# A change to a kernel

A Trainium2 kernel in raw Bass. Each change is traced through the code before it is run; then its result is given, and at the end why.

## The inputs

From the reference program:

~~~python
kernel_name = 'mk_adaln_d1_jaxref_r8_0735a8'
_drawn_inputs = setup_inputs
def setup_inputs(seed: int=0):
    np.random.seed(seed)
    _w = jnp.asarray
    def _L0_attn_setup():
        import jax, jax.numpy as jnp
        import numpy as np
        B, T, D = (4, 512, 128)
        def _ssm(v, A, C):
            decay = jax.nn.sigmoid(A)
            vT = jnp.swapaxes(v, 0, 1)
            def step(h, vt):
                h = decay * h + vt
                return (h, h)
            h0 = jnp.zeros(vT.shape[1:], dtype=v.dtype)
            _, hs = jax.lax.scan(step, h0, vT)
            return jnp.swapaxes(hs, 0, 1) * C
        key = jax.random.key(seed)
        ks = jax.random.split(key, 7)
        s_in = 1.0 / np.sqrt(D)
        return {'x': jax.random.normal(ks[0], (B, T, D), dtype=jnp.float32), 'W_in': jax.random.uniform(ks[1], (D, 2 * D), jnp.float32, -s_in, s_in), 'b_in': jax.random.uniform(ks[2], (2 * D,), jnp.float32, -s_in, s_in), 'A': jax.random.normal(ks[3], (D,), dtype=jnp.float32), 'C': jax.random.normal(ks[4], (D,), dtype=jnp.float32), 'W_out': jax.random.uniform(ks[5], (D, D), jnp.float32, -s_in, s_in), 'b_out': jax.random.uniform(ks[6], (D,), jnp.float32, -s_in, s_in)}
    _L0_attn_in = _L0_attn_setup()
    def _L0_ffn_setup():
        import jax, jax.numpy as jnp
        import numpy as np
        THRESHOLD = 0.1
        key = jax.random.key(seed)
        k1, k2, k3 = jax.random.split(key, 3)
        B, S, D, E = (4, 512, 128, 8)
        inputs = jax.random.normal(k1, (B, S, D), dtype=jnp.float32)
        gate_w = jax.random.normal(k2, (D, E), dtype=jnp.float32) * 0.02
        gate_b = jnp.zeros((E,), dtype=jnp.float32)
        expert_w = jax.random.normal(k3, (E, D, D), dtype=jnp.float32) * 0.02
        expert_b = jnp.zeros((E, D), dtype=jnp.float32)
        return {'inputs': inputs, 'gate_w': gate_w, 'gate_b': gate_b, 'expert_w': expert_w, 'expert_b': expert_b}
    _L0_ffn_in = _L0_ffn_setup()
    _L0_c = _w((lambda *s: np.random.randn(*s).astype(np.float32) * 0.05)(8, 128))
    _L0_wmod = _w((lambda *s: np.random.randn(*s).astype(np.float32) * 0.05)(128, 6 * 128) * 128 ** (-0.5))
    _d = {'L0_attn_x': _L0_attn_in['x'], 'L0_attn_W_in': _L0_attn_in['W_in'], 'L0_attn_b_in': _L0_attn_in['b_in'], 'L0_attn_A': _L0_attn_in['A'], 'L0_attn_C': _L0_attn_in['C'], 'L0_attn_W_out': _L0_attn_in['W_out'], 'L0_attn_b_out': _L0_attn_in['b_out'], 'L0_ffn_gate_w': _L0_ffn_in['gate_w'], 'L0_ffn_gate_b': _L0_ffn_in['gate_b'], 'L0_ffn_expert_w': _L0_ffn_in['expert_w'], 'L0_ffn_expert_b': _L0_ffn_in['expert_b'], 'L0_c': _L0_c, 'L0_wmod': _L0_wmod}
    _x0 = _d['L0_attn_x']
    _d['L0_attn_x'] = jax.random.normal(jax.random.fold_in(jax.random.key(seed), 1), (8, 1024, 128), dtype=_x0.dtype)
    del _x0
    return _d
def setup_inputs(seed=0):
    import zlib
    import numpy as np
    out = dict(_drawn_inputs(seed))
    spreads = {'L0_ffn_gate_b': (0.0, 0.8), 'L0_ffn_expert_b': (0.0, 0.777)}
    factors = {'L0_attn_b_in': 3.692, 'L0_attn_b_out': 4.289, 'L0_ffn_gate_w': 4.616}
    for name, (base, spread) in spreads.items():
        noise = np.random.default_rng([zlib.crc32(name.encode()), seed]).standard_normal(out[name].shape)
        drawn = base * np.exp(spread * noise) if base else spread * noise
        out[name] = jnp.asarray(drawn.astype(out[name].dtype))
    for name, factor in factors.items():
        out[name] = (out[name] * factor).astype(out[name].dtype)
    return out
~~~

## The kernel

This version passes the check below. Parts that the changes do not touch are left out, as marked.

~~~python
from contextlib import ExitStack
import concourse.bass as bass
from concourse import mybir
I32 = mybir.dt.int32
F32 = mybir.dt.float32
F32R = mybir.dt.float32r
BF16 = mybir.dt.bfloat16
ALU = mybir.AluOpType
ACT = mybir.ActivationFunctionType
AX = mybir.AxisListType
P = 128
TILES = 4
GROUP = TILES * P
LN_EPS = 1e-5
THRESHOLD = 0.1
GATE_FLOOR = 0.25
RSQRT_SEED = float(0x5F1FFFF9)
RSQRT_C, RSQRT_D = 0.703952253, 2.38924456
LAST_SCALE = 0.375
SLOTS = 4
RING = 4
HALVES = 8
DVE_HALF = 7
PART = 32
def adaln_kernel(nc, x_d, w_in_d, b_in_d, a_d, c_skip_d, w_out_d, b_out_d, gate_w_d, gate_b_d,
                 expert_w_d, expert_b_d, cond_d, wmod_d, out_d):
    batches, seq, d = x_d.shape
    experts = gate_w_d.shape[1]
    groups = batches * seq // GROUP
    per_batch = seq // GROUP
    assert d == P and experts == 8 and per_batch == 2 and groups % SLOTS == 0
    TE = TILES * experts
# ... lines 33 to 35 left out
    with ExitStack() as ctx:
        def sb(name, shape, dt=F32):
            return ctx.enter_context(nc.sbuf_tensor(name, shape, dt))
        def bank(name):
            return ctx.enter_context(nc.psum_tensor(name, [P, 512], F32))
        def sem(name):
            return ctx.enter_context(nc.semaphore(name))
# ... lines 43 to 49 left out
        gate_b = sb("gate_b", [1, TE])
# ... lines 51 to 73 left out
        b_v_parts = sb("b_v_parts", [PART + 1, P], F32R)
        ones = sb("ones", [PART + 1, GROUP], F32R)
        pick = sb("pick", [PART + batches, batches, P], F32R)
        g_parts = sb("g_parts", [PART + batches, 2 * P], F32R)
# ... lines 78 to 85 left out
        h1_t = sb("h1_t", [P, 2, GROUP])
        h2_t = sb("h2_t", [P, 2, GROUP])
        h2_hi = sb("h2_hi", [P, 2, GROUP], F32R)
        h2_lo = sb("h2_lo", [P, 2, GROUP], F32R)
# ... lines 90 to 101 left out
        l_max = sb("l_max", [P, TILES])
        l_sub = sb("l_sub", [P, TILES, experts])
        l_exp = sb("l_exp", [P, TILES, experts])
        l_sum = sb("l_sum", [P, TILES])
        keep = sb("keep", [P, TILES, experts])
        w_sum = sb("w_sum", [P, TILES])
        w_inv = sb("w_inv", [P, TILES])
        w_kept = sb("w_kept", [P, TILES, experts])
        wts = sb("wts", [P, 2, TILES, experts])
        w_parts = sb("w_parts", [P, 3, TE], F32R)
        w_parts_t = sb("w_parts_t", [3 * TE, 2, P], F32R)
        z = sb("z", [P, 2, TILES, experts, P])
        mix = sb("mix", [P, 2, TILES, P])
        mix_g = sb("mix_g", [P, 2, TILES, P])
        ring = [bank(f"ring{r}") for r in range(RING)]
        bank_a = bank("bank_a")
        bank_b = bank("bank_b")
        bank_v = bank("bank_v")
        bank_g = bank("bank_g")
# ... lines 121 to 151 left out
        x_ready = sem("x_ready")
        bn1_done = sem("bn1_done")
        bn2_done = sem("bn2_done")
        stats_done = sem("stats_done")
        root_step = sem("root_step")
        rstd_ready = sem("rstd_ready")
        xn1_ready = sem("xn1_ready")
        xn2_ready = sem("xn2_ready")
        xt_ready = sem("xt_ready")
        h1_ready = sem("h1_ready")
        v_ready = sem("v_ready")
        g_ready = sem("g_ready")
        scan_done = sem("scan_done")
        gate_done = sem("gate_done")
        y_ready = sem("y_ready")
        o_ready = sem("o_ready")
        x1_ready = sem("x1_ready")
        x1t_ready = sem("x1t_ready")
        h2_ready = sem("h2_ready")
        h2_split = sem("h2_split")
        logit_ready = sem("logit_ready")
        router_step = sem("router_step")
        sub_ready = sem("sub_ready")
        exp_ready = sem("exp_ready")
        w_ready = sem("w_ready")
        hi_part_ready = sem("hi_part_ready")
        wp_ready = sem("wp_ready")
        wt_ready = sem("wt_ready")
        wt_copied = sem("wt_copied")
        bias_ready = sem("bias_ready")
        e_ready = [sem(f"e_ready{r}") for r in range(RING)]
        e_used = [sem(f"e_used{r}") for r in range(RING)]
        pair_added = sem("pair_added")
        mix_step = sem("mix_step")
        mix_ready = sem("mix_ready")
        mixg_ready = sem("mixg_ready")
        out_ready = sem("out_ready")
# ... lines 189 to 193 left out
        def steps(eng, step, first, last):
            for s in range(first, first_looped):
                step(s, 0)
            with eng.Fori(0, looped // SLOTS) as i:
                for s in range(first_looped, first_looped + SLOTS):
                    step(s, i)
            for s in range(first_looped + looped, last + 1):
                step(s, 0)
        def wait_apart(eng, *waits):
            waits = [(semaphore, v if isinstance(v, int) else eng.to_reg(v)) for semaphore, v in waits]
            eng.wait_ge(ident_ready, 1)
            for semaphore, value in waits:
                eng.wait_ge(semaphore, value)
        def split_rows(ops, prep, src, dst, n):
            prep(ops.tensor_copy(dst[0:n, :], src))
            return ops.tensor_tensor(dst[PART:PART + n, :], src, dst[0:n, :].bitcast(F32), ALU.subtract)
        def split_rows_bf(ops, prep, src, rest, mid, dst, n):
            prep(ops.tensor_copy(dst[0:n, :], src))
            prep(ops.tensor_tensor(rest, src, dst[0:n, :], ALU.subtract))
            prep(ops.tensor_copy(dst[PART:PART + n, :], rest))
            prep(ops.tensor_copy(mid, dst[PART:PART + n, :]))
            prep(ops.tensor_tensor(rest, rest, mid, ALU.subtract))
            return ops.tensor_copy(dst[2 * PART:2 * PART + n, :], rest)
        def one_hot():
            return ident[0:batches, 0:batches].unsqueeze(2).to_broadcast([batches, batches, P])
        def tile(buf, slot, j):
            return buf[:, slot, j * P:(j + 1) * P]
        def by_tile(ap):
            return ap.rearrange("p (j n) -> p j n", j=TILES)
        def slot_of(buf, g):
            if isinstance(g, int):
                return by_tile(buf[:, g % SLOTS, :])
            return buf[:, bass.ds(g % SLOTS, 1), :].rearrange("p s (j n) -> p (s j) n", j=TILES)
        @block.sync
        def _(sp):
            def arrived(g):
                sp.wait_ge(x_loaded, 16 * (g + 1 - SLOTS))
                sp.sem_inc(x_ready, 1)
            def refill(g):
                wait_apart(sp, (x1_ready, g + 1))
                sp.dma_start(slot_of(x_in, g), x_g[g + SLOTS]).then_inc(x_loaded, 16)
                arrived(g + SLOTS)
            def store(g):
                wait_apart(sp, (out_ready, g + 1))
                sp.dma_start(out_g[g], slot_of(x1, g)).then_inc(out_sent, 16)
                sp.wait_ge(out_sent, 16 * (g + 1))
                sp.sem_inc(x1_free, 1)
            def first_load(g):
                sp.dma_start(slot_of(x_in, g), x_g[g]).then_inc(x_first[g], 16)
# ... lines 243 to 253 left out
            for g in range(SLOTS):
                sp.wait_ge(x_first[g], 16)
                sp.sem_inc(x_ready, 1)
                if g == 1:
                    sp.wait_ge(zeroed, 3)
                    for part in range(3):
                        for t in range(TILES):
                            r = part * TE + t * experts
                            sp.dma_start(expert_b[r:r + experts, t * P:(t + 1) * P],
                                         expert_b_d).then_inc(bias_in, 16)
            head = 3
# ... lines 265 to 276 left out
        def _(pool):
            made = [0]
            def prep(ins):
                made[0] += 1
                ins.then_inc(pool_prep_step, 1)
                pool.wait_ge(pool_prep_step, made[0])
# ... lines 283 to 290 left out
            for rows in (b_v_parts, g_parts):
                nc.gpsimd.memset(rows[:, :].bitcast(F32), 0.0)
            nc.gpsimd.memset(ones[:, :].bitcast(F32), 1.0).then_inc(zeroed, 1)
            pool.wait_ge(zeroed, 4)
            pool.wait_ge(b_v_in, 16)
            split_rows(nc.gpsimd, prep, b_v_row[:, :], b_v_parts, 1).then_inc(v_bias_ready, 1)
            pool.wait_ge(v_bias_ready, 1)
            def gab():
                pool.wait_ge(vectors_in, 16 * 5)
                pool.wait_ge(guarded, 1)
                prep(nc.gpsimd.tensor_tensor(gab_rows[:, :], g_rows[:, 0:P], b_out_row[:, :], ALU.mult))
                split_rows_bf(nc.gpsimd, prep, gab_rows[:, :], gab_rows[:, :], gab_mid[:, :], gab_parts,
                              batches).then_inc(gab_ready, 1)
                pool.wait_ge(gab_ready, 1)
            def norm(src, slot_src, dst, pair, col):
                for j in range(TILES):
                    last = nc.gpsimd.tensor_scalar(
                        tile(dst, pair % 2, j), tile(src, slot_src, j),
                        neg_mean[:, pair % 2, col + j:col + j + 1],
                        rstd[:, pair % 2, col + j:col + j + 1], ALU.add, ALU.mult)
                return last
            def fold(g, t, q):
                for k in (2 * t, 2 * t + 1):
                    pool.wait_ge(e_used[k % RING], 2 * g + k // RING + 1 + 2 * q)
                nc.gpsimd.tensor_tensor(z[:, g % 2, t, 0:4, :], z[:, g % 2, t, 0:4, :],
                                        z[:, g % 2, t, 4:8, :], ALU.add).then_inc(pair_added, 1)
            def weight_parts(g, q):
                w = wts[:, g % 2].rearrange("p j e -> p (j e)")
                if g >= 1:
                    wait_apart(pool, (w_ready, g + 1 + q), (wt_ready, g + q))
                else:
                    pool.wait_ge(w_ready, g + 1)
                nc.gpsimd.tensor_copy(w_parts[:, 0:3:2, :], w.unsqueeze(1).to_broadcast([P, 2, TE])) \
                    .then_inc(hi_part_ready, 1)
                wait_apart(pool, (hi_part_ready, g + 1 + q))
                nc.gpsimd.tensor_tensor(w_parts[:, 1, :], w, w_parts[:, 0, :].bitcast(F32),
                                        ALU.subtract).then_inc(wp_ready, 1)
            def norm2(g1, q):
                if g1 >= 2:
                    wait_apart(pool, (rstd_ready, g1 + 3 + q), (x1t_ready, g1 - 1 + q))
                else:
                    pool.wait_ge(rstd_ready, g1 + 3)
                norm(x1, g1 % SLOTS, xn2, g1, 0).then_inc(xn2_ready, 1)
            def times_gb(gt, q, b, tiles=TILES):
                wait_apart(pool, (mix_ready, gt + 2 + q))
                if gt == 0:
                    pool.wait_ge(gb_ready, 1)
                nc.gpsimd.tensor_tensor(
                    mix_g[:, gt % 2, 0:tiles, :], mix[:, gt % 2, 0:tiles, :],
                    gb_all[:, bass.ds(b, 1), :].to_broadcast([P, tiles, P]),
                    ALU.mult).then_inc(mixg_ready, 1)
            def add_pairs(g, *waits):
                for semaphore, value in waits:
                    pool.wait_ge(semaphore, value)
                nc.gpsimd.tensor_tensor(z[:, g % 2, 0:2, 0:2, :], z[:, g % 2, 0:2, 0:2, :],
                                        z[:, g % 2, 0:2, 2:4, :], ALU.add).then_inc(pair_added, 1)
            def step(s, i):
                q = SLOTS * i
                g1, g0, gt = s + 1, s, s - 1
                E, T = 0 <= g0 < groups, 0 <= gt < groups
# ... lines 351 to 354 left out
                if T:
                    fold(gt, 2, q)
                if 0 <= g1 + 2 < groups:
                    if g1 >= 0:
# ... lines 359 to 364 left out
                if T:
                    times_gb(gt, q, gt // per_batch + (SLOTS // per_batch) * i)
                if g1 == groups - 2:
                    norm2(groups - 1, 0)
# ... lines 369 to 376 left out
            def ending():
                a, b, c = groups - 3, groups - 2, groups - 1
                fold(a, 2, 0)
                weight_parts(b, 0)
                times_gb(a, 0, a // per_batch)
                fold(b, 1, 0)
                add_pairs(b, (e_used[1], 2 * b + 1), (pair_added, 4 * b + 1))
                weight_parts(c, 0)
                fold(c, 0, 0)
                times_gb(b, 0, b // per_batch)
                add_pairs(c, (pair_added, 4 * b + 3), (e_used[3], 2 * c + 1))
                pool.wait_ge(mixg_ready, b + 1)
                nc.gpsimd.tensor_tensor(x1[:, b % SLOTS, :], mix_g[:, b % 2].rearrange("p j n -> p (j n)"),
                                        x1[:, b % SLOTS, :], ALU.add).then_inc(out_ready, 1)
                times_gb(c, 0, c // per_batch, 2)
                pool.wait_ge(mixg_ready, c + 1)
                nc.gpsimd.tensor_tensor(x1[:, c % SLOTS, 0:2 * P],
                                        mix_g[:, c % 2, 0:2, :].rearrange("p j n -> p (j n)"),
                                        x1[:, c % SLOTS, 0:2 * P], ALU.add).then_inc(last_ready, 1)
# ... lines 396 to 398 left out
        def _(act):
            def column(v):
                return v.rearrange("(p o) -> p o", o=1)
            def row(v):
                return v.rearrange("(o n) -> o n", o=1)
            act.wait_ge(cond_in, 16)
            nc.scalar.activation(cond_tanh[:, :], cond[:, :], ACT.Tanh, scale=0.5).then_inc(tanh_ready, 1)
            act.wait_ge(silu_t_done, 1)
            nc.scalar.mul(silu_t[:, :], bank_a[:, 0:batches], 0.5).then_inc(silu_ready, 1)
            act.wait_ge(zeroed, 2)
            for part in range(2):
# ... lines 410 to 414 left out
            act.dma_start(b_out_row[:, :], row(b_out_d).to_broadcast([batches, P])).then_inc(vectors_in, 16)
            act.dma_start(gate_b[:, :].rearrange("o (j e) -> o j e", j=TILES),
                          row(gate_b_d).unsqueeze(1).to_broadcast([1, TILES, experts])).then_inc(vectors_in, 16)
            act.dma_start(gate_w[:, :], gate_w_d).then_inc(late_in, 16)
            for h in range(2):
# ... lines 420 to 422 left out
            act.wait_ge(vectors_in, 16 * 5)
            nc.scalar.activation(a_tanh[:, :], a_col[:, :], ACT.Tanh, scale=0.5)
            nc.scalar.mul(b_gate_half[:, :], b_gate[:, :], 0.5)
            nc.scalar.mul(c_half[:, :], c_col[:, :], 0.5).then_inc(tanh_ready, 1)
            def late_prep():
                act.wait_ge(late_in, 16 * 3)
                nc.scalar.copy(expert_w_hi[:, :], expert_w[:, :]).then_inc(hi_ready, 1)
                act.wait_ge(bias_in, 16 * 3 * TILES)
                nc.scalar.copy(expert_b_parts[:, :], expert_b[:, :]).then_inc(hi_ready, 1)
            def gb_copy():
                act.wait_ge(outw_ready, 1)
                for h in range(RING):
                    last = nc.scalar.copy(
                        gb_all[:, 2 * h:2 * h + 2, :],
                        ring[h][:, :].rearrange("p (b k n) -> p b k n", b=2, k=2)[:, :, 1, :])
                last.then_inc(gb_ready, 1)
            def mod(k, b):
                return mod_cols[:, k, bass.ds(b, 1)]
            def weigh(g0, k, q):
                r, t, h = k % RING, k // 2, k % 2
                act.wait_ge(e_ready[r], 2 * g0 + k // RING + 1 + 2 * q)
                for e in range(4 * h, 4 * h + 4):
                    last = nc.scalar.activation(
                        z[:, g0 % 2, t, e, :], ring[r][:, (e % 4) * P:(e % 4 + 1) * P], ACT.Copy,
                        scale=wts[:, g0 % 2, t, e:e + 1])
                last.then_inc(e_used[r], 1)
            def second_h(g1, q, b):
                if g1 >= 2:
                    wait_apart(act, (x1t_ready, g1 + 1 + q), (h2_split, g1 - 1 + q),
                               (e_ready[RING - 1], 2 * g1 - 2 + 2 * q))
                else:
                    act.wait_ge(x1t_ready, g1 + 1)
                nc.scalar.activation(h2_t[:, g1 % 2, :], bank_b[:, :], ACT.Identity,
                                     bias=mod(2, b), scale=mod(3, b))
                nc.scalar.activation(h2_hi[:, g1 % 2, :], bank_b[:, :], ACT.Identity,
                                     bias=mod(2, b), scale=mod(3, b)).then_inc(h2_ready, 1)
            def parts_out(g0, q):
                act.wait_ge(wt_ready, g0 + 1 + q)
                nc.scalar.copy(w_parts_t[:, g0 % 2, :], bank_g[0:3 * TE, 0:P]).then_inc(wt_copied, 1)
            def exponentials(g, q):
                act.wait_ge(sub_ready, g + 1 + q)
                nc.scalar.activation(l_exp[:, :, :], l_sub[:, :, :], ACT.Exp).then_inc(exp_ready, 1)
            def step(s, i):
                q = SLOTS * i
                g2, g1, g0, gt = s + 2, s + 1, s, s - 1
                bq = (SLOTS // per_batch) * i
                A, B, E, T = 0 <= g2 < groups, 0 <= g1 < groups, 0 <= g0 < groups, 0 <= gt < groups
                if s == -2:
                    late_prep()
                if T:
                    weigh(gt, 6, q)
                if A:
                    act.wait_ge(g_ready, g2 + 1 + q)
                    if g2 >= 2:
                        act.wait_ge(y_ready, g2 - 1 + q)
                    nc.scalar.activation(gate_th[:, g2 % 2, :], bank_g[:, :], ACT.Tanh,
                                         bias=b_gate_half[:, 0:1], scale=0.5).then_inc(gate_done, 1)
                if E:
                    act.wait_ge(w_ready, g0 + 1 + q)
                    weigh(g0, 0, q)
                if B:
                    second_h(g1, q, g1 // per_batch + bq)
                if E:
                    for k in range(1, 4):
                        weigh(g0, k, q)
                if 0 <= g2 + 1 < groups:
                    if g2 + 1 == 0:
                        act.wait_ge(mod_ready, 1)
                    if g2 >= 1:
                        wait_apart(act, (xt_ready, g2 + 2 + q), (g_ready, g2 + q))
                    else:
                        act.wait_ge(xt_ready, g2 + 2)
                    b = (g2 + 1) // per_batch + bq
                    nc.scalar.activation(h1_t[:, (g2 + 1) % 2, :], (bank_b if s == -2 else bank_a)[:, :],
                                         ACT.Identity,
                                         bias=mod(0, b), scale=mod(1, b)).then_inc(h1_ready, 1)
                if s == -2:
                    gb_copy()
                if E:
                    weigh(g0, 4, q)
                    weigh(g0, 5, q)
                    parts_out(g0, q)
                if B:
                    exponentials(g1, q)
            def ending():
                a, b, c = groups - 3, groups - 2, groups - 1
                weigh(a, 6, 0)
                second_h(c, 0, c // per_batch)
                act.wait_ge(w_ready, b + 1)
                weigh(b, 0, 0)
                weigh(b, 2, 0)
                exponentials(c, 0)
                weigh(b, 3, 0)
                parts_out(b, 0)
                weigh(b, 4, 0)
                weigh(b, 6, 0)
                act.wait_ge(w_ready, c + 1)
                weigh(c, 0, 0)
                weigh(c, 1, 0)
                weigh(c, 2, 0)
                parts_out(c, 0)
                weigh(c, 4, 0)
                weigh(c, 6, 0)
            steps(act, step, -3, groups - 3)
            ending()
        @block.vector
        def _(dve):
            vec = nc.vector
            made = [0]
            def prep(ins):
                made[0] += 1
                ins.then_inc(prep_step, 1)
                dve.wait_ge(prep_step, made[0])
            def picks():
                dve.wait_ge(zeroed, 1)
                for part in range(3):
                    last = vec.tensor_copy(pick_bf[PART * part:PART * part + batches, :, :], one_hot())
                last.then_inc(picks_ready, 1)
            def modulation():
                dve.wait_ge(mod_done, 1)
                for k, plus in ((0, 0.0), (1, 1.0), (2, 0.0), (3, 1.0)):
                    last = vec.tensor_scalar(mod_cols[:, k, :], bank_b[:, k * batches:(k + 1) * batches],
                                             plus, None, ALU.add)
                last.then_inc(mod_ready, 1)
# ... lines 547 to 556 left out
            def out_weights():
                dve.wait_ge(w_out_in, 16)
                dve.wait_ge(tanh_ready, 2)
                vec.tensor_scalar(decay[:, :], a_tanh[:, :], 0.5, 0.5, ALU.mult, ALU.add)
                prep(vec.tensor_scalar(w_outc[:, :], w_out[:, :], c_half[:, 0:1], None, ALU.mult))
                dve.wait_ge(gates_done, 1)
                for h in range(RING):
                    last = vec.tensor_tensor(
                        w_outg[:, 2 * h:2 * h + 2, :],
                        ring[h][:, :].rearrange("p (b k n) -> p b k n", b=2, k=2)[:, :, 0, :],
                        w_outc[:, :].unsqueeze(1).to_broadcast([P, 2, P]), ALU.mult)
                last.then_inc(outw_ready, 1)
            def bias_parts():
                dve.wait_ge(hi_ready, 2)
                low = slice(2 * TE, 3 * TE)
                vec.tensor_tensor(expert_b_parts[low, :], expert_b[low, :],
                                  expert_b_parts[low, :].bitcast(F32), ALU.subtract) \
                    .then_inc(bias_parts_ready, 1)
            def stats(buf, g, bn, j):
                return vec.bn_stats(bn[:, j, :], tile(buf, g % SLOTS, j))
            ROOT = 9
            def root(n, pair, q):
                par = pair % 2
                if n:
                    dve.wait_ge(root_step, ROOT * (pair + 2) + n + ROOT * q)
                else:
                    dve.wait_ge(stats_done, pair + 3 + q)
                if n == 0:
# ... lines 585 to 600 left out
                elif n == 6:
                    ins = vec.scalar_tensor_tensor(out=guess_t[:, :], in0=guess[:, :],
                                                   scalar=LAST_SCALE ** -2, in1=guess[:, :],
                                                   op0=ALU.mult, op1=ALU.mult)
                elif n in (4, 7):
                    ins = vec.tensor_tensor(guess_t[:, :], guess_t[:, :], var_e[:, :], ALU.mult)
                elif n == 8:
                    ins = vec.scalar_tensor_tensor(out=guess_t[:, :], in0=guess_t[:, :], scalar=-10.0 / 3.0,
                                                   in1=guess_t[:, :], op0=ALU.add, op1=ALU.mult)
                else:
                    ins = vec.scalar_tensor_tensor(out=rstd[:, par, :], in0=guess_t[:, :], scalar=5.0,
                                                   in1=guess[:, :], op0=ALU.add, op1=ALU.mult)
                ins.then_inc(rstd_ready if n == ROOT else root_step, 1)
            ROUTER, ROUTER_ALL = 6, 8
            def router(n, g, q):
                def before(k):
                    dve.wait_ge(router_step, ROUTER * g + k + ROUTER * q)
                spread = [P, TILES, experts]
                logit = bank_b[:, 0:TE].rearrange("p (j e) -> p j e", j=TILES)
                if n == 0:
                    dve.wait_ge(logit_ready, g + 1 + q)
                    vec.tensor_reduce(l_max[:, :], logit, AX.X, ALU.max).then_inc(router_step, 1)
                elif n == 1:
                    before(1)
                    vec.tensor_tensor(l_sub[:, :, :], logit,
                                      l_max[:, :].unsqueeze(2).to_broadcast(spread),
                                      ALU.subtract).then_inc(sub_ready, 1)
                elif n == 2:
                    dve.wait_ge(exp_ready, g + 1 + q)
                    vec.tensor_reduce(l_sum[:, :], l_exp[:, :, :], AX.X, ALU.add).then_inc(router_step, 1)
                elif n == 3:
                    before(2)
                    vec.scalar_tensor_tensor(out=keep[:, :, :], in0=l_sum[:, :].unsqueeze(2).to_broadcast(spread),
                                             scalar=THRESHOLD, in1=l_exp[:, :, :],
                                             op0=ALU.mult, op1=ALU.is_le).then_inc(router_step, 1)
                elif n == 4:
                    before(3)
                    vec.tensor_tensor(w_kept[:, :, :], keep[:, :, :], l_exp[:, :, :],
                                      ALU.mult).then_inc(router_step, 1)
                elif n == 5:
                    before(4)
                    vec.tensor_reduce(w_sum[:, :], w_kept[:, :, :], AX.X, ALU.add).then_inc(router_step, 1)
                elif n == 6:
                    before(5)
                    vec.reciprocal(w_inv[:, :], w_sum[:, :]).then_inc(router_step, 1)
                else:
                    before(6)
                    if g >= 2:
                        dve.wait_ge(e_used[2], 2 * g - 2 + 2 * q)
                    vec.tensor_tensor(wts[:, g % 2], w_kept[:, :, :],
                                      w_inv[:, :].unsqueeze(2).to_broadcast(spread),
                                      ALU.mult).then_inc(w_ready, 1)
            def weigh_onto(k, n, g, q):
                if n == 0:
                    count = 2 * g + 1 + k // RING + 2 * q
                    dve.wait_ge(e_ready[k % RING], count)
                    dve.wait_ge(e_used[k % RING - 1], count)
                ins = vec.scalar_tensor_tensor(
                    out=z[:, g % 2, k // 2, n, :], in0=ring[k % RING][:, n * P:(n + 1) * P],
                    scalar=wts[:, g % 2, k // 2, 4 + n:5 + n], in1=z[:, g % 2, k // 2, n, :],
                    op0=ALU.mult, op1=ALU.add)
                if n == 3:
                    ins.then_inc(e_used[k % RING], 1)
            def sum_pairs(g, count):
                dve.wait_ge(pair_added, count)
                return vec.tensor_tensor(mix[:, g % 2, 0:2, :], z[:, g % 2, 0:2, 0, :],
                                         z[:, g % 2, 0:2, 1, :], ALU.add)
            def sum_fours(g, q, count=None):
                if count is not None:
                    dve.wait_ge(pair_added, count)
                dve.wait_ge(e_used[3], 2 * g + 2 + 2 * q)
                vec.tensor_reduce(mix[:, g % 2, 2:4, :],
                                  z[:, g % 2, 2:4, 0:4, :].rearrange("p t e n -> p t n e"),
                                  AX.X, ALU.add).then_inc(mix_step, 1)
            def add_bias(g, q, first=0, last=TILES):
                dve.wait_ge(bias_ready, g + 1 + q)
                dve.wait_ge(mix_step, g + 1 + (1 if first else 0) + q)
                vec.tensor_tensor(mix[:, g % 2, first:last, :], mix[:, g % 2, first:last, :],
                                  by_tile(bank_v[:, :])[:, first:last, :], ALU.add).then_inc(mix_ready, 1)
            def low_part(g, q):
                dve.wait_ge(h2_ready, g + 1 + q)
                vec.tensor_tensor(h2_lo[:, g % 2, :], h2_t[:, g % 2, :],
                                  h2_hi[:, g % 2, :].bitcast(F32), ALU.subtract).then_inc(h2_split, 1)
            def result(g, q):
                dve.wait_ge(mixg_ready, g + 1 + q)
                vec.tensor_tensor(x1[:, g % SLOTS, :], mix_g[:, g % 2].rearrange("p j n -> p (j n)"),
                                  x1[:, g % SLOTS, :], ALU.add).then_inc(out_ready, 1)
            def share(k, g):
                for n in range(4):
                    weigh_onto(k, n, g, 0)
            def step(s, i):
                q = SLOTS * i
                g2, g1, g0, gt = s + 2, s + 1, s, s - 1
                A, B, E, T = 0 <= g2 < groups, 0 <= g1 < groups, 0 <= g0 < groups, 0 <= gt < groups
                next_norm = 0 <= g2 + 2 < groups
                more_x = 0 <= g2 + 3 < groups
                def x_stats(j):
                    if more_x:
                        if j == 0:
                            dve.wait_ge(x_ready, g2 + 4 + q)
                        ins = stats(x_in, g2 + 3, bn1, j)
                        if j == TILES - 1:
                            ins.then_inc(bn1_done, 1)
# ... lines 704 to 709 left out
                if T:
                    sum_pairs(gt, 4 * gt + 3 + 4 * q)
                    sum_fours(gt, q, 4 * gt + 4 + 4 * q)
                if g1 == 0:
                    bias_parts()
                if A:
                    dve.wait_ge(o_ready, g2 + 1 + q)
                    dve.wait_ge(x1_free, g2 + 1 + q)
                    vec.tensor_tensor(x1[:, g2 % SLOTS, :], bank_a[:, :], x_in[:, g2 % SLOTS, :],
                                      ALU.add).then_inc(x1_ready, 1)
                    dve.wait_ge(x1_ready, g2 + 1 + q)
                    for j in range(TILES):
                        last = stats(x1, g2, bn2, j)
                    last.then_inc(bn2_done, 1)
                if A or next_norm:
                    if A:
                        wait_apart(dve, (bn2_done, g2 + 1 + q))
                    else:
                        dve.wait_ge(bn1_done, g2 + 3)
                    for j in range(TILES):
# ... lines 730 to 734 left out
                for n in range(ROOT + 1):
                    if A or next_norm:
                        root(n, g2, q)
                    if n == 0:
                        x_stats(0)
                    if n == 1 and T:
                        add_bias(gt, q)
                    if n == 3:
                        x_stats(1)
                    if n == 4 and B:
                        low_part(g1, q)
                    if n == 5:
                        x_stats(2)
                    if n >= 6 and n < 8 and B:
                        router(n - 6, g1, q)
                    if n == 8:
                        x_stats(3)
                if 0 <= g2 + 1 < groups:
                    dve.wait_ge(v_ready, g2 + 2 + q)
                    if (g2 + 1) % per_batch:
                        dve.wait_ge(scan_done, g2 + 1 + q)
                    vec.tensor_tensor_scan(
                        hs[:, (g2 + 1) % 2, :], decay[:, 0:1].to_broadcast([P, GROUP]), bank_v[:, :],
                        hs[:, g2 % 2, GROUP - 1:GROUP] if (g2 + 1) % per_batch else 0.0,
                        ALU.mult, ALU.add).then_inc(scan_done, 1)
                for n in range(2, ROUTER_ALL):
                    if B:
                        router(n, g1, q)
                    if E and 4 <= n < 8:
                        weigh_onto(DVE_HALF, n - 4, g0, q)
                    if n == 3 and T:
                        result(gt, q)
            def ending():
                a, b, c = groups - 3, groups - 2, groups - 1
                low_part(c, 0)
                sum_pairs(a, 4 * a + 3)
                sum_fours(a, 0, 4 * a + 4)
                router(0, c, 0)
                router(1, c, 0)
                add_bias(a, 0)
                for n in range(2, ROUTER_ALL):
                    router(n, c, 0)
                    if n < 6:
                        weigh_onto(1, n - 2, b, 0)
                share(5, b)
                result(a, 0)
                share(7, b)
                sum_pairs(b, 4 * b + 2)
                sum_fours(b, 0)
                add_bias(b, 0)
                share(3, c)
                share(5, c)
                share(7, c)
                sum_pairs(c, 4 * b + 4).then_inc(mix_step, 1)
                add_bias(c, 0, 0, 2)
                sum_fours(c, 0)
                add_bias(c, 0, 2, TILES)
                dve.wait_ge(mix_ready, c + 3)
                vec.tensor_tensor(mix_g[:, c % 2, 2:4, :], mix[:, c % 2, 2:4, :],
                                  gb_all[:, c // per_batch:c // per_batch + 1, :].to_broadcast([P, 2, P]),
                                  ALU.mult).then_inc(last_step, 1)
                dve.wait_ge(last_step, 1)
                vec.tensor_tensor(x1[:, c % SLOTS, 2 * P:], mix_g[:, c % 2, 2:4, :].rearrange("p j n -> p (j n)"),
                                  x1[:, c % SLOTS, 2 * P:], ALU.add).then_inc(last_ready, 1)
# ... lines 799 to 812 left out
        def _(pe):
            mm = nc.tensor.matmul
            pe.wait_ge(ident_ready, 1)
            pe.wait_ge(silu2_ready, 1)
            nc.tensor.transpose(bank_a[:, 0:batches], cond_silu2[:, :],
                                ident[0:batches, 0:batches]).then_inc(silu_t_done, 1)
            pe.wait_ge(silu_ready, 1)
            pe.wait_ge(wmod_in, 16)
            for k, section in enumerate((0, 1, 3, 4)):
                last = mm(bank_b[:, k * batches:(k + 1) * batches],
                          wmod[:, section * P:(section + 1) * P], silu_t[:, :], start=True, stop=True)
            last.then_inc(mod_done, 1)
            for k, section in enumerate((2, 5)):
                last = mm(bank_v[0:batches, k * P:(k + 1) * P], silu_t[:, :],
                          wmod[:, section * P:(section + 1) * P], start=True, stop=True)
            last.then_inc(mod_done, 1)
            def gate_rows():
                pe.wait_ge(picks_ready, 2)
                pe.wait_ge(gate_parts_ready, 1)
                for b in range(batches):
                    last = mm(ring[b // 2][:, (b % 2) * 2 * P:(b % 2 + 1) * 2 * P], pick[:, b, :],
                              g_parts[:, :], start=True, stop=True)
                last.then_inc(gates_done, 1)
            def turn(bank_x, src, par, done):
                for j in range(TILES):
                    last = nc.tensor.transpose(bank_x[:, j * P:(j + 1) * P], tile(src, par, j), ident[:, :])
                last.then_inc(done, 1)
            def half(k, g0, q):
                r, t, h = k % RING, k // 2, k % 2
                if g0 >= 1 or k >= RING:
                    pe.wait_ge(e_used[r], 2 * g0 + k // RING + 2 * q)
                cols = slice(4 * h * P, (4 * h + 4) * P)
                hi, lo = tile(h2_hi, g0 % 2, t), tile(h2_lo, g0 % 2, t)
                mm(ring[r][:, :], hi, expert_w_hi[:, cols], start=True, stop=False)
                mm(ring[r][:, :], hi, expert_w_lo[:, cols], start=False, stop=False)
                mm(ring[r][:, :], lo, expert_w_hi[:, cols], start=False, stop=True).then_inc(e_ready[r], 1)
            def turn_xn2(g1, q):
                pe.wait_ge(xn2_ready, g1 + 1 + q)
                if g1 >= 1:
                    pe.wait_ge(sub_ready, g1 + q)
                turn(bank_b, xn2, g1 % 2, x1t_ready)
            def mixed_bias(g, q):
                pe.wait_ge(wt_copied, g + 1 + q)
                mm(bank_v[:, :], w_parts_t[:, g % 2, :], expert_b_parts[:, :], start=True,
                   stop=True).then_inc(bias_ready, 1)
            def logits(g1, q):
                pe.wait_ge(h2_ready, g1 + 1 + q)
                mm(bank_b[:, 0:TE], ones[0:1, 0:P].bitcast(F32), gate_b[:, :], start=True, stop=False)
                for j in range(TILES):
                    last = mm(bank_b[:, j * experts:(j + 1) * experts], tile(h2_t, g1 % 2, j),
                              gate_w[:, :], start=False, stop=(j == TILES - 1))
                last.then_inc(logit_ready, 1)
            def turn_parts(g0, gates, q):
                pe.wait_ge(wp_ready, g0 + 1 + q)
                pe.wait_ge(gate_done, gates + q)
                if gates == groups:
                    pe.wait_ge(wt_copied, g0)
                nc.tensor.transpose(bank_g[0:3 * TE, 0:P],
                                    w_parts[:, :, :].bitcast(F32).rearrange("p a b -> p (a b)"),
                                    ident[:, :]).then_inc(wt_ready, 1)
            def step(s, i):
                q = SLOTS * i
                g2, g1, g0, gt = s + 2, s + 1, s, s - 1
                bq = (SLOTS // per_batch) * i
                A, B, E, T = 0 <= g2 < groups, 0 <= g1 < groups, 0 <= g0 < groups, 0 <= gt < groups
                if s == -2:
                    gate_rows()
                if s == 0:
                    pe.wait_ge(lo_ready, 1)
                    pe.wait_ge(gb_ready, 1)
                if A:
# ... lines 884 to 887 left out
                    if g0 >= 1:
                        pe.wait_ge(mix_ready, g0 + q)
                    mm(bank_v[:, :], b_v_parts[:, :], ones[:, :], start=True, stop=False)
                    mm(bank_v[:, :], w_in[:, 0:P], h1_t[:, g2 % 2, :], start=False,
                       stop=True).then_inc(v_ready, 1)
                    if g0 >= 1:
                        pe.wait_ge(wt_copied, g0 + q)
                    mm(bank_g[:, :], w_in[:, P:2 * P], h1_t[:, g2 % 2, :], start=True,
                       stop=True).then_inc(g_ready, 1)
                if E:
                    pe.wait_ge(h2_split, g0 + 1 + q)
                    half(0, g0, q)
                    half(1, g0, q)
                    half(2, g0, q)
                if B:
                    turn_xn2(g1, q)
                if T:
                    if gt == 0:
                        pe.wait_ge(bias_parts_ready, 1)
                    pe.wait_ge(scan_done, g2 + 1 + q)
                    mixed_bias(gt, q)
                if A:
                    pe.wait_ge(y_ready, g2 + 1 + q)
                    if g2 == 0:
                        pe.wait_ge(gab_ready, 1)
                        pe.wait_ge(outw_ready, 1)
                    b = g2 // per_batch + bq
                    mm(bank_a[:, :], pick_bf[:, bass.ds(b, 1), :].rearrange("p b n -> p (b n)"),
                       gab_parts[:, :].unsqueeze(1).to_broadcast([3 * PART, TILES, P]),
                       start=True, stop=False)
                    for j in range(TILES):
                        last = mm(bank_a[:, j * P:(j + 1) * P], tile(y_t, g2 % 2, j),
                                  w_outg[:, bass.ds(b, 1), :].rearrange("p b n -> p (b n)"),
                                  start=False, stop=(j == TILES - 1))
                    last.then_inc(o_ready, 1)
                if E:
                    half(3, g0, q)
                if B:
                    if g1 == 0:
# ... lines 927 to 929 left out
                if E:
                    half(4, g0, q)
                if 0 <= g2 + 1 < groups:
                    pe.wait_ge(xn1_ready, g2 + 2 + q)
                    if g2 >= 1:
                        pe.wait_ge(x1_ready, g2 + 1 + q)
                    turn(bank_b if g2 + 1 == 1 else bank_a, xn1, (g2 + 1) % 2, xt_ready)
                if E:
                    half(5, g0, q)
                    turn_parts(g0, min(g2 + 1, groups), q)
                    half(6, g0, q)
                    half(7, g0, q)
            def ending():
                a, b, c = groups - 3, groups - 2, groups - 1
                pe.wait_ge(h2_split, b + 1)
                half(0, b, 0)
                half(1, b, 0)
                half(2, b, 0)
                turn_xn2(c, 0)
                pe.wait_ge(mix_ready, a + 1)
                mixed_bias(a, 0)
                half(3, b, 0)
                logits(c, 0)
                half(4, b, 0)
                turn_parts(b, groups, 0)
                half(6, b, 0)
                half(5, b, 0)
                half(7, b, 0)
                pe.wait_ge(h2_split, c + 1)
                half(0, c, 0)
                pe.wait_ge(mix_ready, b + 1)
                mixed_bias(b, 0)
                half(2, c, 0)
                half(1, c, 0)
                turn_parts(c, groups, 0)
                half(3, c, 0)
                half(4, c, 0)
                half(5, c, 0)
                pe.wait_ge(mix_ready, c + 1)
                mixed_bias(c, 0)
                half(6, c, 0)
                half(7, c, 0)
            steps(pe, step, -3, groups - 3)
            ending()
_INS = ["L0_attn_x", "L0_attn_W_in", "L0_attn_b_in", "L0_attn_A", "L0_attn_C", "L0_attn_W_out",
        "L0_attn_b_out", "L0_ffn_gate_w", "L0_ffn_gate_b", "L0_ffn_expert_w", "L0_ffn_expert_b",
        "L0_c", "L0_wmod"]
_OUTS = [((8, 1024, 128), "float32")]
def kernel(**inputs):
    import numpy as _np
    import concourse.bacc as _bacc
    from concourse import mybir as _mybir
    from concourse.bass_utils import run_bass_kernel_spmd as _run
    nc = _bacc.Bacc("TRN2", target_bir_lowering=False, num_devices=1)
    arrays, args = {}, []
    for name in _INS:
        a = _np.ascontiguousarray(inputs[name])
        arrays[f"in_{name}_dram"] = a
        args.append(nc.dram_tensor(f"in_{name}_dram", a.shape, _mybir.dt.from_np(a.dtype), kind="ExternalInput").ap())
    for i, (shape, dtype) in enumerate(_OUTS):
        dt = _mybir.dt.from_np(_np.dtype(dtype))
        args.append(nc.dram_tensor(f"out_{i}_dram", shape, dt, kind="ExternalOutput").ap())
    adaln_kernel(nc, *args)
    r = _run(nc, [arrays], core_ids=[0])
    return r.results[0]["out_0_dram"]
~~~

## The check

Each version is built for the chip and then run in the instruction-level simulator with its race detector on. The run must end, and the outputs must be finite and agree with the reference within bounds. A version can fail by a data race, a semaphore race, a deadlock, NaN or inf, wrong values, a read of memory that it has not written, or a refusal by the build. The simulator fills memory that was never written with NaN and refuses most reads of bytes that still belong to an earlier tile. The race detector takes semaphore waits and drains, with what follows from them, as order. Queue order serves between TensorE's matmuls and transposes, except in the row-tile case below; on another engine it does not order a compute instruction's write after an earlier compute instruction's read, whatever the distance. It also counts as data races, when nothing orders them, two engines on one PSUM bank and 32-partition quadrant, reads included; two matmuls from different row tiles of one tiling mode into one bank and quadrant; and two Pool instructions in which different Q7 cores both read or both write the same 16 partitions, the cores being counted from each operand's start partition. A wait on an engine's compute instruction covers its earlier compute instructions. Most reads of SBUF or PSUM bytes last written under another tensor's name are refused, padding included.

## Change 1, to the kernel above

~~~diff
--- before.py
+++ after.py
@@ -167,6 +167,7 @@
         o_ready = sem("o_ready")
         x1_ready = sem("x1_ready")
         x1t_ready = sem("x1t_ready")
+        h2_made = sem("h2_made")
         h2_ready = sem("h2_ready")
         h2_split = sem("h2_split")
         logit_ready = sem("logit_ready")
@@ -216,6 +217,8 @@
             return ops.tensor_copy(dst[2 * PART:2 * PART + n, :], rest)
         def one_hot():
             return ident[0:batches, 0:batches].unsqueeze(2).to_broadcast([batches, batches, P])
+        def logit_bank(g):
+            return bank_a if g == groups - 1 else bank_b
         def tile(buf, slot, j):
             return buf[:, slot, j * P:(j + 1) * P]
         def by_tile(ap):
@@ -453,7 +456,7 @@
                 else:
                     act.wait_ge(x1t_ready, g1 + 1)
                 nc.scalar.activation(h2_t[:, g1 % 2, :], bank_b[:, :], ACT.Identity,
-                                     bias=mod(2, b), scale=mod(3, b))
+                                     bias=mod(2, b), scale=mod(3, b)).then_inc(h2_made, 1)
                 nc.scalar.activation(h2_hi[:, g1 % 2, :], bank_b[:, :], ACT.Identity,
                                      bias=mod(2, b), scale=mod(3, b)).then_inc(h2_ready, 1)
             def parts_out(g0, q):
@@ -507,9 +510,9 @@
             def ending():
                 a, b, c = groups - 3, groups - 2, groups - 1
                 weigh(a, 6, 0)
-                second_h(c, 0, c // per_batch)
                 act.wait_ge(w_ready, b + 1)
                 weigh(b, 0, 0)
+                second_h(c, 0, c // per_batch)
                 weigh(b, 2, 0)
                 exponentials(c, 0)
                 weigh(b, 3, 0)
@@ -616,7 +619,7 @@
                 def before(k):
                     dve.wait_ge(router_step, ROUTER * g + k + ROUTER * q)
                 spread = [P, TILES, experts]
-                logit = bank_b[:, 0:TE].rearrange("p (j e) -> p j e", j=TILES)
+                logit = logit_bank(g)[:, 0:TE].rearrange("p (j e) -> p j e", j=TILES)
                 if n == 0:
                     dve.wait_ge(logit_ready, g + 1 + q)
                     vec.tensor_reduce(l_max[:, :], logit, AX.X, ALU.max).then_inc(router_step, 1)
@@ -757,25 +760,28 @@
                         hs[:, (g2 + 1) % 2, :], decay[:, 0:1].to_broadcast([P, GROUP]), bank_v[:, :],
                         hs[:, g2 % 2, GROUP - 1:GROUP] if (g2 + 1) % per_batch else 0.0,
                         ALU.mult, ALU.add).then_inc(scan_done, 1)
+                spread_out = g1 < groups - 2
                 for n in range(2, ROUTER_ALL):
                     if B:
                         router(n, g1, q)
-                    if E and 4 <= n < 8:
+                    if E and spread_out and 4 <= n < 8:
                         weigh_onto(DVE_HALF, n - 4, g0, q)
-                    if n == 3 and T:
+                    if n == 3 and T and spread_out:
                         result(gt, q)
+                if not spread_out:
+                    share(DVE_HALF, g0)
+                    result(gt, q)
             def ending():
                 a, b, c = groups - 3, groups - 2, groups - 1
+                share(1, b)
                 low_part(c, 0)
-                sum_pairs(a, 4 * a + 3)
-                sum_fours(a, 0, 4 * a + 4)
-                router(0, c, 0)
-                router(1, c, 0)
+                for n in range(ROUTER_ALL):
+                    router(n, c, 0)
+                    if n == 1:
+                        sum_pairs(a, 4 * a + 3)
+                    if n == 2:
+                        sum_fours(a, 0, 4 * a + 4)
                 add_bias(a, 0)
-                for n in range(2, ROUTER_ALL):
-                    router(n, c, 0)
-                    if n < 6:
-                        weigh_onto(1, n - 2, b, 0)
                 share(5, b)
                 result(a, 0)
                 share(7, b)
@@ -856,10 +862,15 @@
                 mm(bank_v[:, :], w_parts_t[:, g % 2, :], expert_b_parts[:, :], start=True,
                    stop=True).then_inc(bias_ready, 1)
             def logits(g1, q):
-                pe.wait_ge(h2_ready, g1 + 1 + q)
-                mm(bank_b[:, 0:TE], ones[0:1, 0:P].bitcast(F32), gate_b[:, :], start=True, stop=False)
+                if g1 < groups - 1:
+                    pe.wait_ge(h2_ready, g1 + 1 + q)
+                else:
+                    pe.wait_ge(h2_made, g1 + 1)
+                    pe.wait_ge(x1_ready, g1 + 1)
+                bank_l = logit_bank(g1)
+                mm(bank_l[:, 0:TE], ones[0:1, 0:P].bitcast(F32), gate_b[:, :], start=True, stop=False)
                 for j in range(TILES):
-                    last = mm(bank_b[:, j * experts:(j + 1) * experts], tile(h2_t, g1 % 2, j),
+                    last = mm(bank_l[:, j * experts:(j + 1) * experts], tile(h2_t, g1 % 2, j),
                               gate_w[:, :], start=False, stop=(j == TILES - 1))
                 last.then_inc(logit_ready, 1)
             def turn_parts(g0, gates, q):
@@ -952,15 +963,15 @@
                 logits(c, 0)
                 half(4, b, 0)
                 turn_parts(b, groups, 0)
+                half(5, b, 0)
                 half(6, b, 0)
-                half(5, b, 0)
                 half(7, b, 0)
                 pe.wait_ge(h2_split, c + 1)
                 half(0, c, 0)
                 pe.wait_ge(mix_ready, b + 1)
                 mixed_bias(b, 0)
+                half(1, c, 0)
                 half(2, c, 0)
-                half(1, c, 0)
                 turn_parts(c, groups, 0)
                 half(3, c, 0)
                 half(4, c, 0)
~~~

### Trace

1. The hunks, in diff order.
   - New semaphore `h2_made`.
   - New `logit_bank(g)`: `bank_a` for group 15, otherwise `bank_b`.
   - ACT `second_h`: the `h2_t` write now increments `h2_made`.
   - ACT `ending`: `second_h(c)` moves behind `weigh(b, 0)`.
   - DVE `router`: `logit` is read from `logit_bank(g)`.
   - DVE `step`: when `g1 >= groups - 2`, half 7 and `result` come after the router. DVE `ending`: `share(1, b)` goes first, the router runs unbroken, the sums of `a` go inside it, and `add_bias(a)` goes after it.
   - PE `logits`: for group 15 it waits on `h2_made` and `x1_ready` and writes `bank_a`.
   - PE `ending`: halves 5/6 of b and 1/2 of c swap order.

2. Numbers: groups = 8*1024/512 = 16, a = 13, b = 14, c = 15. Slot parity is 1, 0, 1. `steps` ends at s = 13, where g2, g1, g0, gt = 15, 14, 13, 12. `spread_out` is `g1 < 14`, so it is true at s = -3 and at s = 5 and false only at s = 13. The bounds of `Fori` are left out. However, `g2 + 1 < groups` fails at s = 13, so the passing code can only run it unrolled, with i = 0. `share` with q = 0 then gives the right counts, and it is defined above `step`.

3. Does `h2_made` count right? `second_h` runs once for each group 0..15, so the total is 16, and only `logits(15)` waits, for 16. Only ACT increments it, and the value needs every increment. The increment sits on the activation that writes `h2_t`, so it signals completion. `h2_hi` is not read by `logits`; the halves of c still wait `h2_split` 16, which follows `h2_ready` 16. No semaphore ambiguity arises.

4. Is `bank_a` free for the last logits? Its final group's writer is the `o_ready` matmul group for 15 on PE itself. Its reader is DVE's `x1` addition, which increments `x1_ready` to 16, and `pe.wait_ge(x1_ready, g1 + 1)` waits for 16. ACT's last read, `h1_t` for 15, precedes the matmuls that consumed it. `turn(bank_a...)` for group 16 does not exist. Afterwards only the router reads the bank, after `logit_ready` 16. ACT may meanwhile still read `bank_b` for `h2_hi`, a different bank.

5. Are the logits' values right there? The first matmul has `start=True` over columns 0:32. By the Trainium skill's PSUM page that clears the written-bits of the bank in those quadrants and overwrites; the four `start=False` matmuls add on columns just set. `gate_b` is [1, 32], with the same K = 1 operands as before. Both uses, router 0 and 1, go through `logit`, hence `bank_a`. Group 14 uses `bank_b` on both sides.

6. ACT's new order: could `weigh(b, 0)` in front of `second_h(c)` hang? It waits `w_ready` 15 (router 7 of 14, DVE step 13) and `e_ready[0]` 29 (`half(0, b)`). That half is first in PE's ending and waits `h2_split` 15 and `e_used[0]` 28, both from step 13. None needs group 15's `h2`. `second_h(c)` then waits `x1t_ready` 16, `h2_split` 14 and `e_ready[3]` 28, the last from `half(7, 13)`. No cycle.

7. DVE step 13: `share(7, 13)` waits `e_ready[3]` 28 and `e_used[2]` 28, the latter from `weigh(a, 6)`, first in ACT's ending. `result(12)` then waits `mixg_ready` 13, from Pool's `times_gb(12)`, which needs `mix_ready` 14 from `add_bias(12)`, earlier in the step. Parts of Pool's step are left out, but the printed consumers of `out_ready` are stores, so delaying `result(12)` blocks no printed compute. `times_gb(14)` overwrites that `mix_g` slot only after `mix_ready` 16, later on DVE.

8. DVE ending: `share(1, b)` waits `e_ready[1]` 29 and `e_used[0]` 29. The moved `weigh(b, 0)` supplies the latter before ACT, in its ending, needs anything from group 15. Is its `wts[:, 0]` read ordered after the DVE write, given that the skill says the Vector drain does not make a same-engine read-after-write safe? `e_used[0]` 29 comes from ACT work that waited `w_ready` 15, so the chain orders it. The `z` input is covered by the same count.

9. The router of c: logits need `half(3, b)` first on PE, which waits `e_used[3]` 28, from `share(7, 13)`, already ahead on DVE. `mixed_bias(a)` needs `mix_ready` 14 and `wt_copied` 14, both from step 13. Router 1 gives `sub_ready` 16; ACT's `exponentials(c)` stands behind `weigh(b, 2)`, whose half 2 precedes on PE and needs only `e_used[2]` 28. So router 2's `exp_ready` 16 arrives. `router_step` waits stay at 90 + k, unaffected by the sums placed between.

10. Overwrites on DVE, where queue order is no cover. `l_max` of 15 follows the read by router 1 of 14 through `sub_ready` 15, which PE waits in `turn_xn2(c)` before `logit_ready` 16. Router 2's `l_sum` follows `exp_ready` 16, itself after `sub_ready` 16. Router 7 writes `wts[:, 1]` after `before(6)`, which covers `share(7, 13)`'s reads; ACT's reads are covered by `e_used[2]` 28. Pool's `weight_parts(13)` is covered since PE's `half(6, 13)` follows the `wp_ready` 14 wait.

11. Sums of a: `sum_pairs(a)` waits `pair_added` 55 and `sum_fours(a)` waits 56 and `e_used[3]` 28; Pool's `fold(a, 2)` heads its ending and needs counts of 28. `mix[:, 1]` is free: `result(11)` waited for the Pool reader. `add_bias(a)` waits `mix_step` 14, covering both sums. Does group 15 overwrite `z[:, 1]` too early? ACT's `weigh(c, 0)` waits `w_ready` 16, and router 7 still comes after both sums, which sit at n = 1 and n = 2. That closes it.

12. Does the later `add_bias(a)` starve anyone? Pool's `weight_parts(b)` precedes `times_gb(a)`, so PE's `turn_parts(b)` is supplied; nothing in the router of c needs `times_gb(a)`. PE `mixed_bias(b)` needs `mix_ready` 15 afterwards. `add_pairs(b)` waits `e_used[1]` 29, from `share(1, b)`.

13. The swaps on PE: `half(5, b)` needs `e_used[1]` 29, given early by `share(1, b)`; `half(6, b)` needs `e_used[2]` 29 from `weigh(b, 2)`; `half(7, b)` needs `e_used[3]` 29 from `weigh(b, 3)`. `half(1, c)` needs `e_used[1]` 30 from `share(5, b)`, which needs `weigh(b, 4)` (`e_used[0]` 30) and precedes `result(a)`. `half(2, c)` needs `e_used[2]` 30 from `weigh(b, 6)`. ACT then takes c's 0, 1, 2 in PE's order. `turn_parts(c)` needs `weight_parts(c)`, behind `add_pairs(b)` and `w_ready` 16; all come without those halves.

14. Tail: `share(3, c)` needs `e_used[2]` 31 from `weigh(c, 2)`; `share(5, c)` needs `e_used[0]` 32 from `weigh(c, 4)`, after `parts_out(c)`. `mixed_bias(c)` needs `mix_ready` 16 from `add_bias(b)`, ahead of these shares. No circular wait remains. No new buffer is allocated, and each moved operand keeps its engine and memory.

15. Weighing: the riskiest new access is the write of group 15's logits into `bank_a`; `pe.wait_ge(x1_ready, g1 + 1)` closes it against DVE's last read, and `h2_made` 16 supplies its operand. The traced waits complete in order and no unordered overwrite was found. The remaining doubt lies in the left-out Pool and loop lines. The forecast is a pass.

Verdict before the run: it passes the check (chance of passing: 90 in 100).

### Result

The version passed the check.

## Why change 1 passed

A near version failed with a data race:

~~~text
PsumBankConflict: PSUM bank conflict (core 0): PE WRITE(bank_b) and the earlier Activation READ(bank_b) both use PSUM bank 5, partitions 0-31, and nothing orders them: the earlier instruction is Activation instruction #27 and engine PE is only synchronized with Activation instructions through #26.
Prior Instruction I-591 : ACT Activation out=[dt.float32r@h2_hi_set:[[1024, 128], [1, 512]]] in=[dt.float32@bank_b_set:[[512, 128], [1, 512]], dt.float32@mod_cols_set+16:[[32, 128], [1, 1]], dt.float32@mod_cols_set+24:[[32, 128], [1, 1]], 0] func=ActivationFunctionType.Identity  update:S[h2_ready]++1
[cut]
~~~

From that version to this one:

~~~diff
--- before.py
+++ after.py
@@ -218,4 +218,6 @@
         def one_hot():
             return ident[0:batches, 0:batches].unsqueeze(2).to_broadcast([batches, batches, P])
+        def logit_bank(g):
+            return bank_a if g == groups - 1 else bank_b
         def tile(buf, slot, j):
             return buf[:, slot, j * P:(j + 1) * P]
@@ -618,5 +620,5 @@
                     dve.wait_ge(router_step, ROUTER * g + k + ROUTER * q)
                 spread = [P, TILES, experts]
-                logit = bank_b[:, 0:TE].rearrange("p (j e) -> p j e", j=TILES)
+                logit = logit_bank(g)[:, 0:TE].rearrange("p (j e) -> p j e", j=TILES)
                 if n == 0:
                     dve.wait_ge(logit_ready, g + 1 + q)
@@ -861,8 +863,13 @@
                    stop=True).then_inc(bias_ready, 1)
             def logits(g1, q):
-                pe.wait_ge(h2_made, g1 + 1 + q)
-                mm(bank_b[:, 0:TE], ones[0:1, 0:P].bitcast(F32), gate_b[:, :], start=True, stop=False)
+                if g1 < groups - 1:
+                    pe.wait_ge(h2_ready, g1 + 1 + q)
+                else:
+                    pe.wait_ge(h2_made, g1 + 1)
+                    pe.wait_ge(x1_ready, g1 + 1)
+                bank_l = logit_bank(g1)
+                mm(bank_l[:, 0:TE], ones[0:1, 0:P].bitcast(F32), gate_b[:, :], start=True, stop=False)
                 for j in range(TILES):
-                    last = mm(bank_b[:, j * experts:(j + 1) * experts], tile(h2_t, g1 % 2, j),
+                    last = mm(bank_l[:, j * experts:(j + 1) * experts], tile(h2_t, g1 % 2, j),
                               gate_w[:, :], start=False, stop=(j == TILES - 1))
                 last.then_inc(logit_ready, 1)
~~~

The easiest place to break was `logits`. `second_h` reads `bank_b` twice on ACT: first for `h2_t`, which increments `h2_made`, then for `h2_hi`, which increments `h2_ready`. Waiting only on `h2_made` leaves the second read open.

The near version had `pe.wait_ge(h2_made, g1 + 1 + q)` for every group, followed by a PE write to `bank_b`. Its message names that pair: the earlier ACT read producing `h2_hi`, instruction #27, against a PE write, with PE synchronized only through #26. The PE instruction is cut; it is likely the `ones`/`gate_b` matmul, and #26 is likely the `h2_t` activation.

This version waits `h2_ready` for groups 0 to 14. Only group 15 uses the earlier `h2_made`, and `logit_bank` sends its logits to `bank_a`, so the late `h2_hi` read touches another bank. `pe.wait_ge(x1_ready, g1 + 1)` waits for 16, after DVE's last `bank_a` read before these logits. The router reads through the same `logit_bank`, so writer and reader agree.

The deciding rule is in the message and the PSUM skill page: two engines on one bank and quadrant need an order, reads included. The page reports real errors on trn2; the near version on a chip is not run.

The trace in hindsight. The forecast was right. Step 4 decided it: it closed `bank_a` with `x1_ready` 16 and noted that ACT "may meanwhile still read `bank_b` for `h2_hi`, a different bank", group 15's case of the read in the near version's message. The message itself shows slot 0 of `h2_hi` and `mod_cols` column 0, so group 0; for that group the kept `h2_ready` wait gives the order, and step 3 had noted that only `logits(15)` waits on `h2_made`. Step 5 added that group 14 keeps writer and reader on `bank_b`.

Recounted: `e_used[0]` 29 for `share(1, b)`, `pair_added` 55 and 56, and `router_step` 90 + k all agree.

Steps 7, 9, 12 and 14 use `mix_ready` one above the printed `add_bias` count; the extra increment must sit in left-out lines, and they do not say so. Step 2 rested on left-out `Fori` bounds, and step 7 on left-out Pool lines. The pass settles both for the simulator only.

To carry over. When a PE wait is moved from an engine's last read of a PSUM bank to an earlier instruction, and nothing else orders that read before the PE write, check that the PE write goes to a different bank or quadrant, and that the last reader there is ordered before it.
